# A change to a kernel

A Trainium2 kernel in raw Bass. Each change is traced through the code before it is run; then its result is given, and at the end why.

## The inputs

The reference program's inputs, by name, type and shape:

~~~text
x: float32 [8, 112, 256]
ctx_512: float32 [8, 375, 128]
mask_BxSxS_ik0: int32 [8, 112, 112]
mask_Bx1xS2_if1: int32 [8, 1, 375]
L0_xattn_Wq: float32 [256, 256]
L0_xattn_bq: float32 [256]
L0_xattn_Wk: float32 [128, 256]
L0_xattn_bk: float32 [256]
L0_xattn_Wv: float32 [128, 256]
L0_xattn_bv: float32 [256]
L0_xattn_Wo: float32 [256, 256]
L0_xattn_bo: float32 [256]
L1_xattn_Wq: float32 [256, 256]
L1_xattn_bq: float32 [256]
L1_xattn_Wk: float32 [128, 256]
L1_xattn_bk: float32 [256]
L1_xattn_Wv: float32 [128, 256]
L1_xattn_bv: float32 [256]
L1_xattn_gamma: float32 [256]
L1_xattn_beta: float32 [256]
L2_xattn_Wq: float32 [256, 256]
L2_xattn_bq: float32 [256]
L2_xattn_Wk: float32 [128, 256]
L2_xattn_bk: float32 [256]
L2_xattn_Wv: float32 [128, 256]
L2_xattn_bv: float32 [256]
L2_xattn_Wo: float32 [256, 256]
L2_xattn_bo: float32 [256]
L3_xattn_norm_g: float32 [256]
L3_xattn_norm_b: float32 [256]
L3_xattn_sa_kv: float32 [6, 256, 2048]
L3_xattn_sa_q: float32 [6, 256, 1024]
L3_xattn_sa_ow: float32 [6, 1024, 256]
L3_xattn_sa_ob: float32 [6, 256]
L3_xattn_ca_kv: float32 [6, 128, 2048]
L3_xattn_ca_q: float32 [6, 256, 1024]
L3_xattn_ca_ow: float32 [6, 1024, 256]
L3_xattn_ca_ob: float32 [6, 256]
L3_xattn_ff_w1: float32 [6, 256, 1024]
L3_xattn_ff_b1: float32 [6, 1024]
L3_xattn_ff_w2: float32 [6, 1024, 256]
L3_xattn_ff_b2: float32 [6, 256]
L3_xattn_pre_g: float32 [6, 256]
L3_xattn_pre_b: float32 [6, 256]
~~~

## The kernel

This version passes the check below. Parts that the changes do not touch are left out, as marked.

~~~python
import concourse.bass as bass
from concourse import mybir
from contextlib import ExitStack
def attention_layers(nc, x, ctx_nat, ctx_tr, self_mask, ctx_mask, front, dec, out):
    f32, f32r, i32 = mybir.dt.float32, mybir.dt.float32r, mybir.dt.int32
    ALU, ACT, AX = mybir.AluOpType, mybir.ActivationFunctionType, mybir.AxisListType
    ds = bass.ds
    B, S, E = x.shape
    _, S2, C = ctx_nat.shape
    L, _, HDIM = dec["sa_q"].shape
    P = 128
    EK = E // P
    D = 64
    H = HDIM // D
    HC = HDIM // P
    FC = dec["ff_w1"].shape[2] // P
    NB = 2
    PAIRS = B // NB
    T2 = NB * S
    KJ = 3
    KR = S2 // KJ
    G = 4
    GB = H // G
    SG = NB * GB
# ... lines 25 to 30 left out
    NU = PAIRS
    assert B == NU * NB and NU % 2 == 0
    FRONT_TR = ("proj0", "sum0")
    IN_PARTS = [(l, name) for l in range(L) for name in ("sa_v", "sa_q", "sa_k")]
    LAYER_ROUNDS = EK * len(IN_PARTS) // L
# ... lines 36 to 42 stand in the diff
    QC = {"proj0": V2, "proj1": 1 + V2, "tr0": 0, "tr1": 0}
    QC_SETS = (("proj0", "proj1"), ("tr0", "tr1"))
    QC_FILLS = HALF // 2
    Q_END = 1 + V2 + QC_FILLS + HC
    CV_FILLS = HALF // 2
    CA_OUT = Q_END + CV_FILLS
    FF_OUT = CA_OUT + 1 + FC // 2
    PROBS = 6
    ROWS = H * S
    TB = ROWS // P
    NT = NB * TB
    HALVES = 4
    HT = NT // HALVES
# ... lines 56 to 62 left out
    assert ROWS % P == 0 and TB % (HALVES // NB) == 0 and KB % PIECES == 0 and HT * P == ROWS // 2
    DUOS = SG // 2
    KEY_STEPS = {t: c for c, t in enumerate((1, 2, 3, 4, 6, 7, 9, 10))}
    QUERY_STEPS = {t: c for c, t in enumerate((14, 16, 17, 19, 21, 23, NT, NT + 2))}
    SUM_STEPS = {HT * m + t: (m, i) for m in range(HALVES - 1) for i, t in enumerate((11, 13, 15))}
    SUM_STEPS.update({NT + 4 + i: (HALVES - 1, i) for i in range(PIECES)})
    TAKE_STEPS = {HT * m + 16: m for m in range(HALVES - 2)}
    SCORE_0 = NT + 1
    END = NT + 4 + PIECES
    SUM_Q = 2
    SUM_BANKS = ("sum0", "sum1", "tr0", "tr1")
    BEFORE_SUMS = {"sum0": 1 + HALF, "sum1": 1 + HALF, "tr0": QC_FILLS, "tr1": QC_FILLS}
    MAIN = {"proj0": V2 + QC_FILLS + HC + CV_FILLS + 1 + FC // 2 + 1, "proj1": FF_OUT + 1, "score0": (SG + NT) // 2,
# ... lines 76 to 85 stand in the diff
            self.part, self.it, self.n = part, it, {}
            self.self_0 = NT if part == 2 else 0
            self.tr_0 = QC_FILLS + HALVES if part == 2 else 0
        def base(self, name):
# ... lines 90 to 93 left out
            return FRONT[name] + BETWEEN.get(name, 0) + self.it * MAIN[name]
        def at(self, name, k):
            return self.base(name) + k
        def emptied(self, name, k):
            return self.base(name) + k + 1
        def next(self, name):
            self.n[name] = self.n.get(name, 0) + 1
            return self.n[name] - 1
        def check(self):
            want = (FRONT, BETWEEN, MAIN)[self.part]
            for name, n in self.n.items():
                assert n == want[name], (name, n, want[name])
    def rounds_in(it):
        l, p = it // PAIRS, it % PAIRS
        if l == L - 1 or p * ITERATION_ROUNDS >= LAYER_ROUNDS:
            return ()
        first = LAYER_ROUNDS * (l + 1) + ITERATION_ROUNDS * p
        return tuple(range(first, first + ITERATION_ROUNDS))
# ... lines 112 to 114 left out
    with scope:
        def sb(name, shape, dt=f32):
            return scope.enter_context(nc.sbuf_tensor(name, shape, dt))
        def in_one_place(name, name_r, shape, dt=f32, dt_r=f32r):
            with nc.sbuf_tensor(name, shape, dt) as first:
                pass
            return first, sb(name_r, shape, dt_r)
        def sem(name):
            return scope.enter_context(nc.semaphore(name))
        ident = sb("ident", [P, P])
        eps = sb("eps", [S, 2, NB])
        minus_half = sb("minus_half", [S, NB])
# ... lines 127 to 140 left out
        norm = sb("norm", [P, 2, EK])
        pre = sb("pre", [P, 2, EK])
        o_bias = sb("o_bias", [S, 3, E])
        tw = sb("tw", [S, NB, E])
        stats = sb("stats", [S, NB, 6])
        mv2 = sb("mv", [S, NU, NB, 2])
        mv = mv2[:, 0]
        veps = sb("veps", [S, NU, NB])
        rstd2 = sb("rstd", [S, NU, NB])
# ... lines 150 to 161 left out
        tn, tn_next = (q_flat[0:S, n:n + NB * E].rearrange("p (b e) -> p b e", b=NB) for n in (0, FC * T2))
# ... lines 163 to 165 left out
        prob = sb("prob", [P, PROBS, G * S])
# ... lines 167 to 174 left out
        rtotal = sb("rtotal", [P, G * SG + NT])
# ... lines 176 to 180 left out
        def context_rows(m, g):
            b, first = m // (HALVES // NB), m % (HALVES // NB) * HT * P
# ... lines 183 to 205 left out
        faT = [tnT_next] + [by_chunk(kT_flat[:, u * EK * T2:(u + 1) * EK * T2]) for u in range(NU - 1)]
        fcT = [kT_flat[:, 6 * T2:7 * T2], kT_flat[:, 7 * T2:8 * T2], f1_flat[:, 8 * T2:9 * T2], low_1[:, NB * E:NB * E + T2]]
        ftw = [tw, by_batch(f2_flat[0:S, k_end:k_end + NB * E]), by_batch(low_0[0:S, 5 * E:7 * E]), by_batch(low_1[0:S, 0:NB * E])]
# ... lines 209 to 215 left out
        banks = {n: scope.enter_context(nc.psum_tensor(n, [P, 512], f32))
                 for n in ("proj0", "proj1", "score0", "score1", "tr0", "tr1", "sum0", "sum1")}
        ready = {n: sem(f"{n}_ready") for n in banks}
        taken = {n: sem(f"{n}_taken") for n in banks if "score" not in n}
        setup_ids = sem("setup_ids")
        setup_done = sem("setup_done")
        front_loaded = [sem(f"front_loaded{n}") for n in range(3)]
        rows_loaded = sem("rows_loaded")
        x_loaded = sem("x_loaded")
        fmask_loaded = sem("fmask_loaded")
        ctx_masked = sem("ctx_masked")
        ctx_loaded = sem("ctx_loaded")
        smask_loaded = sem("smask_loaded")
        cmask_loaded = sem("cmask_loaded")
        smask_used = sem("smask_used")
        cbias_written = sem("cbias_written")
        loaded = {n: sem(f"{n}_loaded") for n in
                  ("w_q", "w_k", "w_v", "first_w_q", "first_w_v", "first_w_k", "stage", "w_o", "c_q", "c_kT", "c_v", "c_o", "f_1", "f_2", "small", "sa_ob", "ca_ob")}
        dve_step = sem("dve_step")
        pool_step = sem("pool_step")
        passed = sem("passed")
# ... lines 237 to 242 stand in the diff
        rtotal_ready = sem("rtotal_ready")
        prob_ready = sem("prob_ready")
        turned = sem("turned")
        pool_passed = sem("pool_passed")
        split_ready = sem("split_ready")
        high_ready = sem("high_ready")
        tn_full_ready = sem("tn_full_ready")
        tn_high_ready = sem("tn_high_ready")
        tn_low_ready = sem("tn_low_ready")
        stage_step = sem("stage_step")
        parts_ready = sem("parts_ready")
        parts_stored = sem("parts_stored")
        stored = sem("stored")
# ... lines 256 to 261 left out
        def _(sp):
# ... lines 263 to 278 left out
            def load_pair_smask(p):
                sp.dma_start(smask[:, :, :], self_mask[ds(p * NB, NB)].rearrange("b q k -> q b k")).then_inc(smask_loaded, 16)
# ... lines 281 to 338 left out
            for n, name in enumerate(("norm_g", "norm_b")):
                sp.dma_start(norm[:, n, :], dec[name]).then_inc(rows_loaded, 16)
            load_pair_smask(0)
# ... lines 342 to 361 left out
            sp.wait_ge(ready["proj1"], Place(START).at("proj1", HC))
            load_raw(LAYER_ROUNDS)
            for it in range(L * PAIRS):
                at = Place(MAIN_LOOP, it)
                l, p = it // PAIRS, it % PAIRS
# ... lines 367 to 372 stand in the diff
                    sp.wait_ge(ready["proj1"], at.at("proj1", SA_OUT + 1))
                    load_w_o(l + 1)
# ... lines 375 to 382 stand in the diff
                for r in rounds[1:2]:
                    store_parts(r)
                    load_raw(r + 1)
                sp.wait_ge(ready["proj1"], at.at("proj1", 1 + V2 + QC_FILLS + HC // 2))
                load_ff(l)
                if it == L * PAIRS - 1:
                    break
                sp.wait_ge(ready["proj1"], at.at("proj1", CA_OUT + 1))
                load_pair_cmask(next_p)
                load_pair_ctx4(next_p)
# ... lines 393 to 401 left out
        def _(pool):
            pool.memset(ident[:, :], 0.0).then_inc(setup_ids, 1)
            pool.memset(eps[:, 0, :], 1e-5)
            pool.memset(eps[:, 1, :], 1e-6)
            pool.memset(minus_half[:, :], -0.5)
            pool.memset(cbias[:, :, :], 0.0)
            pool.memset(prob[:, :, :], 0.0)
# ... lines 409 to 416 left out
            def inverse_std(at, which, u=0):
                k = at.next("stats")
                pool.wait_ge(stats_ready, at.at("stats", k + 1))
                pool.tensor_tensor(veps[:, u], mv2[:, u, :, 1], eps[:, which, :], ALU.add).then_inc(pool_step, 1)
                pool.wait_ge(pool_step, at.at("pool", at.next("pool") + 1))
                pool.tensor_tensor(rstd2[:, u], veps[:, u], minus_half[:, :], ALU.pow).then_inc(rstd_ready, 1)
            def add_bias(bias, tw=tw):
                pool.tensor_tensor(tw[:, :, :], tw[:, :, :], bias.unsqueeze(1).broadcast_to([S, NB, E]), ALU.add)\
# ... lines 425 to 432 left out
            def load_parts(it, which, name):
                l = min(it // PAIRS, L - 1)
# ... lines 435 to 444 left out
            for u in range(NU):
                inverse_std(at, 1, u)
            for u in range(NU):
                name = FRONT_TR[u % 2]
# ... lines 449 to 454 stand in the diff
                pool.wait_ge(rtotal_ready, at.at("rtotal", k + 1))
# ... lines 456 to 463 stand in the diff
                    pool.wait_ge(ready["proj1"], at.at("proj1", HC + V2))
                    load_parts(0, "sa_v", "w_v")
            at.check()
            for l in range(L):
                for p in range(PAIRS):
                    it = l * PAIRS + p
                    at = Place(MAIN_LOOP, it)
                    rounds = rounds_in(it)
                    pool.wait_ge(loaded["sa_ob"], (l + 1) * 16)
                    pool.wait_ge(taken["proj1"], at.emptied("proj1", 0))
                    pool.tensor_tensor(tw[:, :, :], t_all[:, ds(p * NB, NB), :],
                                       o_bias[:, 0, :].unsqueeze(1).broadcast_to([S, NB, E]), ALU.add).then_inc(resid_ready, 1)
                    load_parts(it + 1, "sa_k", "w_k")
                    pool.wait_ge(ctx_masked, PAIRS)
                    whole = ctxT[:, ds(p * (NB * S2), NB * S2)].rearrange("p (b s) -> p b s", b=NB)
                    pool.tensor_copy(ctx_parts[:, 0, :, 0:S2], whole).then_inc(pool_step, 1)
                    pool.wait_ge(pool_step, at.at("pool", at.next("pool") + 1))
                    pool.sem_inc(pool_passed, 1)
                    pool.tensor_tensor(ctx_parts[:, 1, :, 0:S2], whole, ctx_parts[:, 0, :, 0:S2].bitcast(f32), ALU.subtract)\
# ... lines 483 to 489 stand in the diff
                    pool.wait_ge(ready["proj1"], at.at("proj1", SA_OUT + 1 + V2))
                    load_parts(it + 1, "sa_q", "w_q")
                    for r in rounds[1:2]:
                        parts_of_weights(r)
                    for i in range(NT):
                        row = prob[:, i % PROBS, 0:S2]
                        pool.wait_ge(rtotal_ready, at.at("rtotal", i + 1))
                        pool.tensor_tensor(row, row, rtotal[:, G * SG + i:G * SG + i + 1].broadcast_to([P, S2]),
                                           ALU.mult).then_inc(prob_ready, 1)
                    if it < L * PAIRS - 1:
                        pool.wait_ge(ready["proj1"], at.at("proj1", Q_END))
# ... lines 501 to 513 stand in the diff
        def _(pe):
            def fill(at, name):
                if name in taken:
                    pe.wait_ge(taken[name], at.emptied(name, at.next(name)))
                return banks[name]
            def done(ins, name):
                ins.then_inc(ready[name], 1)
            def transposes_of(at, a, name="proj0"):
                bank = fill(at, name)
                for k in range(EK):
                    for b in range(NB):
                        ins = pe.transpose(bank[:, k * T2 + b * S:k * T2 + (b + 1) * S], a[:, b, k * P:(k + 1) * P],
                                           ident[0:S, 0:S])
                done(ins, name)
            def project(at, name, weights, moving):
                bank = fill(at, name)
                for k, (w, m) in enumerate(zip(weights, moving)):
                    ins = pe.matmul(bank[0:w.shape[1], 0:m.shape[1]], w, m, start=k == 0, stop=k == len(weights) - 1)
                done(ins, name)
            def out_rows(at, stationary, weights, written=0, slots=("proj1",), between=None):
                counts = dict(at.n)
                for b in range(NB):
                    if between and b == 1:
                        between()
                    if b < len(slots):
                        bank, col = fill(at, slots[b]), 0
# ... lines 540 to 552 left out
            for n in range(3):
                before = at.n.get("proj1", 0)
                pe.wait_ge(front_loaded[n], 16 * FRONT_DMAS[n])
                for u in range(NU):
                    if n == 1:
                        pe.wait_ge(taken["proj1"], at.emptied("proj1", before - NU + u + 1))
                    if n == 2:
                        pe.wait_ge(tn_ready, at.at("tn", u + 1))
# ... lines 561 to 574 left out
                def front_scores(u):
                    for b in range(NB):
# ... lines 577 to 580 left out
                        if k >= NB:
                            if (k - NB) // (NU * NB) == 1:
                                pe.wait_ge(exp_ready, at.at("exp", k - NB + 1))
# ... lines 584 to 604 left out
                if n != 1:
                    for u in range(NU):
                        for b in range(NB):
                            name = f"tr{b}"
                            pe.wait_ge(prob_ready, at.at("prob", (n * NU + u) * NB + b + 1))
# ... lines 610 to 618 left out
                for u in range(NU):
                    for b in range(NB):
                        if n != 1:
                            pe.wait_ge(taken[f"tr{b}"], at.emptied(f"tr{b}", before.get(f"tr{b}", 0) + u + 1))
                        else:
                            pe.wait_ge(prob_ready, at.at("prob", (n * NU + u) * NB + b + 1))
                        project(at, f"sum{b}", [fctxN[u][:, b, j, :] for j in range(KJ)],
                                [probT[:, b, j, u * S:(u + 1) * S] for j in range(KJ)])
                for u in range(NU):
# ... lines 628 to 632 left out
                    else:
                        bank = fill(at, "proj1")
# ... lines 635 to 640 left out
                        done(ins, "proj1")
                if n != 1:
                    for u in range(NU):
                        pe.wait_ge(taken["proj0"], at.emptied("proj0", before["proj0"] + u + 1))
                        out_rows(at, [faT[u][:, e, :] for e in range(EK)], [fwo[n][:, e, :] for e in range(EK)])
# ... lines 646 to 653 stand in the diff
                cols = slice(c * P, (c + 1) * P)
                project(at, name, [w[:, n, k, cols] for n in (0, 1, 0) for k in range(EK)],
                        [m[:, k, :] for m in (high, high, low) for k in range(EK)])
            def chunked(at, w, m, chunks):
# ... lines 658 to 669 left out
            OUT_SLOTS = ("sum1", "proj1")
            def self_scores(at, duo):
                b, c = heads_of(duo)
                pe.wait_ge(negmax_ready, at.at("negmax", at.self_0 + 2 * duo))
                for n in range(G):
                    for h in range(2):
                        rows = slice(h * D, (h + 1) * D)
                        ins = pe.matmul(banks[f"score{h}"][0:S, n * S:(n + 1) * S], qT[rows, c + n, b * S:(b + 1) * S],
                                        kT[rows, c + n, b * S:(b + 1) * S], start=True, stop=True)
                        if n == G - 1:
                            done(ins, f"score{h}")
            def self_transposes(at, g):
                k = at.self_0 + g
                pe.wait_ge(prob_ready, at.at("prob", k + 1))
# ... lines 684 to 730 left out
            for l in range(L):
                for p in range(PAIRS):
                    it = l * PAIRS + p
# ... lines 734 to 737 left out
                    pe.wait_ge(taken["proj0"], at.emptied("proj0", 0))
                    pe.wait_ge(tn_high_ready, at.at("tn_high", 0))
                    pe.wait_ge(tn_low_ready, at.at("tn_high", 0))
                    pe.wait_ge(loaded["w_v"], (it + 1) * 16)
# ... lines 742 to 770 left out
                    pe.wait_ge(ctx_loaded, 16 * PAIRS + (it + 1) * (16 * CTX_DMAS))
                    pe.wait_ge(split_ready, it + 1)
                    for t in range(END):
                        if t < NT:
# ... lines 775 to 784 left out
                            high, low = (a[:, b, tile] for a in (qc_high, qc_low))
                            project(at, f"score{t % 2}", [high, high, low], [ctx_parts[:, n, b, :] for n in (0, 1, 0)])
                        if t in KEY_STEPS:
                            c = KEY_STEPS[t]
                            if c == 0:
                                pe.wait_ge(loaded["w_k"], (it + 1) * 16)
                            projected_in_parts(at, f"proj{c % 2}", w_kf_parts, tnT_next_high, tnT_next_low, c)
                        if t in QUERY_STEPS:
                            c = QUERY_STEPS[t]
                            if c == 0:
                                pe.wait_ge(loaded["w_q"], (it + 1) * 16)
                            projected_in_parts(at, f"proj{c % 2}", w_vq_parts, tnT_next_high, tnT_next_low, c)
                        if t in SUM_STEPS:
                            m, piece = SUM_STEPS[t]
                            if piece == 0:
                                pe.wait_ge(turned, at.at("turned", HT * (m + 1)))
                                sum_banks = [fill(at, name) for name in SUM_BANKS]
                            for j in range(piece * (KB // PIECES), (piece + 1) * (KB // PIECES)):
                                for g, (name, bank) in enumerate(zip(SUM_BANKS, sum_banks)):
                                    keys_of = slice(g * R, g * R + KEYS[j])
# ... lines 805 to 807 left out
                                    if j == KB - 1:
                                        done(ins, name)
# ... lines 810 to 814 left out
                    for c in range(HC):
                        if c % (HC // 2) == 0:
                            m = HALVES // NB + c // (HC // 2)
# ... lines 818 to 820 left out
                        if c % 2 == 0:
                            bank = fill(at, name)
                        for n in range(2):
                            h = 2 * c + n
                            ins = pe.matmul(bank[n * D:(n + 1) * D, c % 2 * T2:(c % 2 + 1) * T2], c_v[:, h * D:(h + 1) * D],
                                            cT[:, :, h * S:(h + 1) * S], start=True, stop=True)
                        if c % 2 == 1:
                            done(ins, name)
                    self_scores(at, 1)
                    weights("c_o")
                    out_rows(at, [oT[:, c, :] for c in range(HC)], [c_o[:, c, :] for c in range(HC)], written=2,
                             slots=OUT_SLOTS)
# ... lines 833 to 840 stand in the diff
                    emptied(at, "proj0")
                    chunked(at, f_1, tnT, (0, 1))
                    self_sums(at, 1)
                    chunked(at, f_1, tnT, (2, 3))
                    self_scores(at, 3)
                    chunked(at, f_1, tnT, range(4, FC))
                    pe.wait_ge(loaded["f_2"], (it + 1) * 16)
                    def between():
                        for g in range(4, 8):
                            self_transposes(at, g)
                            if g == 5:
                                normed(at, 2, "proj0", tn_next)
                        self_sums(at, 2)
                    out_rows(at, [hT[:, c, :] for c in range(FC)], [f_2[:, c, :] for c in range(FC)], written=1,
                             slots=OUT_SLOTS, between=between)
# ... lines 856 to 858 left out
        def _(act):
            def filled(at, name):
                act.wait_ge(ready[name], at.at(name, at.next(name) + 1))
# ... lines 862 to 873 left out
            for n in range(3):
                def front_query(u):
                    bank = filled(at, "proj0")
                    plus(fqT[u][:, 0, :], bank[:, 0:T2], fcol[:, n, 0, 0:1]).then_inc(taken["proj0"], 1)
                def front_keys(u):
                    for b in range(NB):
                        bank = filled(at, "proj0")
                        plus(fkT[u][:, b, 0, :], bank[:, 0:S2], fcol[:, n, 1, 0:1]).then_inc(taken["proj0"], 1)
# ... lines 882 to 896 left out
                for u in range(NU):
                    name = FRONT_TR[u % 2]
                    bank = filled(at, name)
                    copy(ftnT[u][:, :, :].rearrange("p k t -> p (k t)"), bank[:, 0:EK * T2]).then_inc(taken[name], 1)
# ... lines 901 to 916 left out
                if n != 1:
                    for u in range(NU):
                        bank = filled(at, "proj0")
                        plus(faT[u][:, 0, :], bank[:, 0:T2], fcol[:, n, 2, 0:1]).then_inc(taken["proj0"], 1)
            def normed(at, o, scale_bias, name, to_parts=False):
                bank = filled(at, name)
                for k in range(EK):
                    ins = act.activation(o[:, k, :], bank[:, k * T2:(k + 1) * T2], ACT.Identity,
                                         scale=scale_bias[:, 0, k:k + 1], bias=scale_bias[:, 1, k:k + 1])
                    if to_parts:
                        ins.then_inc(tn_full_ready, 1)
                if to_parts:
                    act.wait_ge(tn_full_ready, EK * at.at("tn_high", at.next("tn_high") + 1))
                    act.sem_inc(taken[name], 1)
                else:
                    ins.then_inc(taken[name], 1)
# ... lines 933 to 943 left out
            def chunk(at, o, n, func=ACT.Copy, **kw):
                bank = filled(at, "proj0")
                act.activation(o, bank[0:o.shape[0], 0:n], func, **kw).then_inc(taken["proj0"], 1)
# ... lines 947 to 955 left out
            def attended(at, duo):
                b, c = heads_of(duo)
                bank = filled(at, "sum0")
                copy(oT[:, c:c + G, b * S:(b + 1) * S], bank[:, 0:G * S].rearrange("p (n s) -> p n s", n=G))\
                    .then_inc(taken["sum0"], 1)
# ... lines 961 to 986 left out
            for l in range(L):
                for p in range(PAIRS):
# ... lines 989 to 992 left out
                    def upper_part(c):
                        name = QC_SETS[c // 2 % 2][c % 2]
                        act.wait_ge(ready[name], at.at(name, QC[name] + c // 4 + 1))
                        first = c // 2 * G + c % 2
                        copy(heads(qc_high, first), banks[name][:, 0:2 * T2].rearrange("p (n b s) -> p n b s", n=2, b=NB))\
                            .then_inc(high_ready, 1)
                    for n in range(0, HC + 2, 2):
                        if n < HC:
                            bank = filled(at, "sum0")
                            copy(qcaT[:, n, :], bank[:, 0:T2]).then_inc(taken["sum0"], 1)
# ... lines 1003 to 1005 left out
                    at.n["proj0"] += QC_FILLS
# ... lines 1007 to 1011 left out
                    for t in range(NT):
                        row = prob[:, t % PROBS, 0:S2]
                        softmax_row(at, t, row, row, -1.0, G * SG + t)
# ... lines 1015 to 1020 left out
                    queries(at, HC - 2)
                    contexts(2)
                    self_exponentials(at, 0)
                    contexts(3)
                    chunk(at, oT[:, 0:2, :].rearrange("p c t -> p (c t)"), 2 * T2)
                    self_exponentials(at, 1)
                    chunk(at, oT[:, 4:6, :].rearrange("p c t -> p (c t)"), 2 * T2)
# ... lines 1028 to 1036 stand in the diff
                            self_exponentials(at, 4, range(c, c + 2))
                        chunk(at, hT[:, c, :], T2, ACT.Relu, bias=f_b1[:, c:c + 1])
                        if c < FC // 2:
                            self_exponentials(at, 5, range(c, c + 2))
# ... lines 1041 to 1044 left out
                    normed(at, tnT_next_full, norm, "proj0", True)
                    self_probabilities(at, 6)
                    attended(at, 2)
                    assert at.n["proj0"] == MAIN["proj0"] and at.n["tr0"] == MAIN["tr0"] and at.n["sum0"] == MAIN["sum0"]
        @block.vector
        def _(dve):
            def filled(at, name):
                dve.wait_ge(ready[name], at.at(name, at.next(name) + 1))
# ... lines 1053 to 1056 left out
            def link(at, ins):
                ins.then_inc(dve_step, 1)
                linked(at)
            def linked(at):
                gate(dve_step, at.at("dve", at.next("dve") + 1))
            def plus(o, i, bias):
                return dve.tensor_scalar(o, i, bias, None, ALU.add)
            def statistics(at, a, u=0):
                for b in range(NB):
                    ins = dve.bn_stats(stats[:, b, :], a[:, b, :])
                variances(at, ins, u)
            def variances(at, ins, u=0):
                link(at, ins)
                for b in range(NB):
                    ins = dve.bn_aggr(mv2[:, u, b, :], stats[:, b, :])
                ins.then_inc(stats_ready, 1)
            def wait_rstd(at):
# ... lines 1074 to 1082 stand in the diff
            dve.wait_ge(setup_done, 1)
            at = Place(FRONT_LOOP)
            dve.wait_ge(x_loaded, 16 * NU)
            for n in range(3):
                def front_query(u):
                    bank = filled(at, "proj1")
                    plus(fqT[u][:, 1, :], bank[:, 0:T2], fcol[:, n, 0, 1:2]).then_inc(taken["proj1"], 1)
# ... lines 1090 to 1093 left out
                def columns_of(m):
                    return slice(NU * NB + KJ * m, NU * NB + KJ * (m + 1))
                def front_maxima(u):
                    for b in range(NB):
                        m = NB * u + b
                        if n != 1:
                            k = at.next(f"score{b}")
                            gate(ready[f"score{b}"], at.at(f"score{b}", k + 1))
                            dve.tensor_tensor_reduce(out=fprob[m][0:S, 0:S2], in0=banks[f"score{b}"][0:S, 0:S2], in1=cbias[0:S, b, :],
                                                     scale=-FRONT_SCALE, scalar=3.4e38, op0=ALU.add, op1=ALU.min,
                                                     accum_out=negmax[0:S, m:m + 1]).then_inc(negmax_ready, 1)
                        else:
                            bank = filled(at, f"score{b}")
                            link(at, dve.reduce_max(rtotal[0:KR, columns_of(m)],
                                                    bank[0:KR, 0:KJ * S].rearrange("p (j s) -> p j s", j=KJ), AX.X))
                            dve.tensor_scalar(negmax[0:KR, columns_of(m)], rtotal[0:KR, columns_of(m)], -FRONT_SCALE,
                                              None, ALU.mult).then_inc(negmax_ready, 1)
                def front_normalise(u):
                    wait_rstd(at)
                    for b in range(NB):
                        ins = dve.scalar_tensor_tensor(ftn[u][:, b, :], ftw[u][:, b, :], mv2[:, u, b, 0:1], fbias[0:S, 3, :],
                                                       ALU.subtract, ALU.mult)
                    link(at, ins)
                    for b in range(NB):
                        ins = dve.scalar_tensor_tensor(ftw[u][:, b, :], ftn[u][:, b, :], rstd2[:, u, b:b + 1], fbias[0:S, 4, :],
                                                       ALU.mult, ALU.add)
                    ins.then_inc(tn_ready, 1)
                def front_probabilities(u):
                    for b in range(NB):
                        m = NB * u + b
                        dve.wait_ge(exp_ready, at.at("exp", (n * NU + u) * NB + b + 1))
# ... lines 1125 to 1146 left out
                if n != 1:
                    for u in range(NU):
                        bank = filled(at, "tr1")
                        dve.tensor_copy(probT[:, 1, :, u * S:(u + 1) * S],
                                        bank[0:KR, 0:KJ * S].rearrange("p (j s) -> p j s", j=KJ)).then_inc(taken["tr1"], 1)
                for u in range(NU):
                    bank = filled(at, "sum1")
                    dve.tensor_copy(fcT[u][:, S:T2], bank[:, 0:S]).then_inc(taken["sum1"], 1)
# ... lines 1155 to 1160 left out
                if n != 1:
                    for u in range(NU):
                        bank = filled(at, "proj1")
                        plus(faT[u][:, 1, :], bank[:, 0:T2], fcol[:, n, 2, 1:2]).then_inc(taken["proj1"], 1)
                for u in range(NU):
                    if n != 1:
                        dve.wait_ge(resid_ready, at.at("resid", at.next("resid") + 1))
                    bank = filled(at, "proj1")
                    dve.tensor_tensor(t_all[:, u * NB:(u + 1) * NB, :] if n == 2 else ftw[u][:, :, :],
                                      bank[0:S, 0:NB * E].rearrange("p (b e) -> p b e", b=NB),
# ... lines 1171 to 1177 stand in the diff
                        dve.wait_ge(taken["proj1"], at.emptied("proj1", at.n["proj1"]))
                        statistics(at, ftw[u], u)
                        if u > 0:
                            front_normalise(u - 1)
# ... lines 1182 to 1184 left out
            def parts_of_normed(at, full, high, low):
                done = at.at("tn_high", at.next("tn_high") + 1)
                for k in range(EK):
                    dve.wait_ge(tn_full_ready, EK * (done - 1) + k + 1)
                    ins = dve.tensor_copy(high[:, k, :], full[:, k, :])
                ins.then_inc(tn_high_ready, 1)
                gate(tn_high_ready, done)
                dve.tensor_tensor(low[:, :, :], full[:, :, :], high[:, :, :].bitcast(f32), ALU.subtract).then_inc(tn_low_ready, 1)
            def chunk(at, o, n):
                bank = filled(at, "proj1")
                dve.tensor_copy(o, bank[0:o.shape[0], 0:n]).then_inc(taken["proj1"], 1)
            def values(at, b):
                chunk(at, v[:, b, 512:1024], 512)
            def new_smask(it):
                dve.wait_ge(smask_loaded, (it + 1) * 16)
                dve.tensor_scalar(sbias[:, :, :], smask[:, :, :], 0.0, SELF_MASKED, ALU.is_equal, ALU.mult)\
                    .then_inc(smask_used, 1)
                gate(smask_used, it + 1)
            def self_reciprocals(at, g):
                cols = slice(G * g, G * g + G)
                dve.wait_ge(exp_ready, at.at("exp", at.self_0 + g + 1))
                dve.reciprocal(rtotal[0:S, cols], total[0:S, cols]).then_inc(rtotal_ready, 1)
# ... lines 1207 to 1210 left out
            def self_maxima(at, g):
# ... lines 1212 to 1216 left out
                for h in range(G):
                    col = G * g + h
                    ins = dve.tensor_tensor_reduce(out=prob[0:S, k % PROBS, h * S:(h + 1) * S],
                                                   in0=banks[name][0:S, h * S:(h + 1) * S], in1=sbias[:, g // GB, :],
                                                   scale=-SCALE, scalar=3.4e38, op0=ALU.add, op1=ALU.min,
                                                   accum_out=negmax[0:S, col:col + 1])
                ins.then_inc(negmax_ready, 1)
            def self_probabilities(at, g):
                bank = filled(at, "tr1")
                dve.tensor_copy(probT[0:S, 1, g // 2 % 2, :], bank[0:S, 0:G * S]).then_inc(taken["tr1"], 1)
            def attended(at, duo):
                b, c = heads_of(duo)
                bank = filled(at, "sum1")
                dve.tensor_copy(oT[:, c:c + G, b * S:(b + 1) * S], bank[:, 0:G * S].rearrange("p (n s) -> p n s", n=G))\
                    .then_inc(taken["sum1"], 1)
            at = START_PLACE
# ... lines 1233 to 1237 left out
            self_maxima(at, 0)
            self_maxima(at, 1)
            for c in range(G + 1, HC, 2):
                queries(at, c)
# ... lines 1242 to 1248 stand in the diff
            normed(at, second, tn_next)
            values(at, 0)
            self_reciprocals(at, 1)
            values(at, 1)
# ... lines 1253 to 1262 left out
            attended(at, 1)
# ... lines 1264 to 1268 left out
            attended(at, 3)
            at.check()
            for l in range(L):
                for p in range(PAIRS):
                    it = l * PAIRS + p
                    at = Place(MAIN_LOOP, it)
                    next_tokens = t_all[:, ds((p + 2) % PAIRS * NB, NB), :]
                    def residual(o, with_statistics=True, between=None):
                        dve.wait_ge(resid_ready, at.at("resid", at.next("resid") + 1))
                        for b, name in enumerate(("sum1", "proj1")):
                            if between and b == 1:
                                between()
                            bank = filled(at, name)
# ... lines 1282 to 1296 stand in the diff
                    def lower_part(c):
                        name = QC_SETS[c // 2 % 2][c % 2]
                        first = c // 2 * G + c % 2
                        dve.wait_ge(high_ready, at.at("high", c + 1))
                        dve.tensor_tensor(heads(qc_low, first), banks[name][:, 0:2 * T2].rearrange("p (n b s) -> p n b s", n=2, b=NB),
                                          heads(qc_high, first).bitcast(f32), ALU.subtract).then_inc(taken[name], 1)
                    for n in range(1, HC + 3, 2):
                        if n < HC:
                            bank = filled(at, "sum1")
                            dve.tensor_copy(qcaT[:, n, :], bank[:, 0:T2]).then_inc(taken["sum1"], 1)
                        if 3 <= n < HC:
# ... lines 1308 to 1310 left out
                    at.n["tr1"] = QC_FILLS
                    def contexts(m):
                        for g, name in ((1, "sum1"), (3, "tr1")):
# ... lines 1314 to 1316 left out
                    for t in range(NT + TURN_LAG):
                        if t < NT:
                            name = f"score{t % 2}"
                            col = G * SG + t
                            gate(ready[name], at.at(name, t // 2 + 1))
                            dve.tensor_tensor_reduce(out=prob[:, t % PROBS, 0:S2], in0=banks[name][:, 0:S2],
                                                     in1=cbias[:, t // TB, :], scale=-SCALE, scalar=3.4e38,
                                                     op0=ALU.add, op1=ALU.min, accum_out=negmax[:, col:col + 1])\
                                .then_inc(negmax_ready, 1)
                        if t < 2:
                            lower_part(HC - 2 + t)
                        if 0 <= t - 1 < NT:
                            col = G * SG + t - 1
                            dve.wait_ge(exp_ready, at.at("exp", t))
                            dve.reciprocal(rtotal[:, col:col + 1], total[:, col:col + 1]).then_inc(rtotal_ready, 1)
                        if 0 <= t - TURN_LAG < NT:
# ... lines 1333 to 1337 left out
                            dve.wait_ge(prob_ready, at.at("prob", i + 1))
                            dve.transpose(pT[:, m % 2, i % HT, :], prob[:, i % PROBS, 0:S2B]).then_inc(turned, 1)
                        if KEY_STEPS.get(t, 0) % 2 == 1:
                            keys(at, KEY_STEPS[t])
                        if t < NT and QUERY_STEPS.get(t, 0) % 2 == 1:
# ... lines 1343 to 1348 left out
                    queries(at, HC - 1)
                    self_reciprocals(at, 0)
                    contexts(3)
                    chunk(at, oT[:, 2:4, :].rearrange("p c t -> p (c t)"), 2 * T2)
                    self_reciprocals(at, 1)
                    chunk(at, oT[:, 6:8, :].rearrange("p c t -> p (c t)"), 2 * T2)
                    self_maxima(at, 2)
                    self_maxima(at, 3)
# ... lines 1357 to 1363 stand in the diff
                    def hidden(c):
                        bank = filled(at, "proj1")
                        dve.tensor_scalar(hT[:, c, :], bank[:, 0:T2], f_b1[:, c:c + 1], 0.0, ALU.add, ALU.max)\
                            .then_inc(taken["proj1"], 1)
                    hidden(1)
                    self_reciprocals(at, 4)
                    attended(at, 1)
                    hidden(3)
                    self_reciprocals(at, 5)
                    self_maxima(at, 6)
                    hidden(5)
# ... lines 1375 to 1381 stand in the diff
                        self_probabilities(at, 5)
                        self_probabilities(at, 7)
# ... lines 1384 to 1390 stand in the diff
_FRONT = [["Wq", "bq", "Wk", "bk", "Wv", "bv", "Wo", "bo"], ["Wq", "bq", "Wk", "bk", "Wv", "bv", "gamma", "beta"],
          ["Wq", "bq", "Wk", "bk", "Wv", "bv", "Wo", "bo"]]
def kernel(**inputs):
    import numpy as _np
# ... lines 1395 to 1420 left out
~~~

## The check

Each version is built for the chip and then run in the instruction-level simulator with its race detector on. The run must end, and the outputs must be finite and agree with the reference within bounds. A version can fail by a data race, a semaphore race, a deadlock, NaN or inf, wrong values, a read of memory that it has not written, or a refusal by the build. The simulator fills memory that was never written with NaN and refuses most reads of bytes that still belong to an earlier tile.

## Change 1, to the kernel above

~~~diff
--- before.py
+++ after.py
@@ -36,7 +36,7 @@
     ITERATION_ROUNDS = 2
     FRONT = {"proj0": 14 * NU - 3 * NU // 2, "proj1": 14 * NU, "score0": 3 * NU, "score1": 3 * NU, "tr0": 2 * NU,
              "tr1": 2 * NU, "sum0": 3 * NU + 3 * NU // 2, "sum1": 3 * NU, "stats": NU, "tn": NU, "resid": 2 * NU, "negmax": 3 * NB * NU,
-             "exp": 3 * NB * NU, "prob": 3 * NB * NU, "rtotal": 0, "turned": 0, "dve": (4 * NB + 2) * NU, "pool": NU, "high": 0, "tn_high": 0}
+             "exp": 3 * NB * NU, "prob": 3 * NB * NU, "rtotal": 0, "turned": 0, "dve": (4 * NB + 2) * NU, "pool": NU, "high": 0, "tn_high": 0, "norm": 0}
     SELF_MASKED = -1.0e30
     HALF = HC // 2
     SA_OUT = 0
@@ -76,10 +76,10 @@
             "score1": (SG + NT) // 2, "tr0": QC_FILLS + HALVES + SG // 2, "tr1": QC_FILLS + HALVES + SG // 2,
             "sum0": 1 + HALF + HALVES + DUOS // 2, "sum1": 1 + HALF + HALVES + 1 + DUOS // 2 + 1,
             "stats": 3, "tn": 3 * NB, "resid": 3, "negmax": SG + NT, "exp": SG + NT,
-            "prob": SG + NT, "rtotal": SG + NT, "turned": NT, "dve": 3, "pool": 4, "high": HC, "tn_high": 1}
+            "prob": SG + NT, "rtotal": SG + NT, "turned": NT, "dve": 3 + NB, "norm": 3 * NB, "pool": 1 + 3 * NB, "high": HC, "tn_high": 1}
     BETWEEN = {"proj0": 2 + V2 + HC, "proj1": V2 + HC, "score0": SG // 2, "score1": SG // 2, "tr0": SG // 2, "tr1": SG // 2,
                "sum0": DUOS // 2, "sum1": DUOS // 2, "stats": 2, "tn": 2 * NB, "negmax": SG, "exp": SG, "prob": SG,
-               "rtotal": SG, "dve": 2, "pool": 2, "tn_high": 1}
+               "rtotal": SG, "dve": 2, "pool": 2 * NB, "norm": 2 * NB, "tn_high": 1}
     FRONT_LOOP, START, MAIN_LOOP = range(3)
     class Place:
         def __init__(self, part, it=0):
@@ -237,6 +237,8 @@
         stats_ready = sem("stats_ready")
         rstd_ready = sem("rstd_ready")
         tn_ready = sem("tn_ready")
+        mv_ready = sem("mv_ready")
+        deviation_ready = sem("deviation_ready")
         resid_ready = sem("resid_ready")
         negmax_ready = sem("negmax_ready")
         exp_ready = sem("exp_ready")
@@ -367,6 +369,8 @@
                 next_p = (p + 1) % PAIRS
                 new_layer = p == PAIRS - 1 and l < L - 1
                 rounds = rounds_in(it)
+                sp.wait_ge(smask_used, it + 1)
+                load_pair_smask(next_p)
                 if new_layer:
                     sp.wait_ge(resid_ready, at.at("resid", 1))
                     load_out_bias(0, "sa_ob", l + 1)
@@ -375,8 +379,6 @@
                 for r in rounds[0:1]:
                     store_parts(r)
                     load_raw(r + 1)
-                sp.wait_ge(smask_used, it + 1)
-                load_pair_smask(next_p)
                 if new_layer:
                     sp.wait_ge(resid_ready, at.at("resid", 2))
                     load_out_bias(1, "ca_ob", l + 1)
@@ -449,6 +451,13 @@
                 before = {"proj0": 9 * NU - NU, "sum0": 2 * NU + NU}[name]
                 pool.wait_ge(ready[name], at.at(name, before + u // 2 + 1))
                 add_bias(fbias[0:S, 1, :], ftw[u])
+            def inverse_deviation(at):
+                k = at.next("norm")
+                pool.wait_ge(mv_ready, at.at("norm", k + 1))
+                b = slice(k % NB, k % NB + 1)
+                pool.tensor_tensor(veps[:, 0, b], mv2[:, 0, b, 1], eps[:, 0, b], ALU.add).then_inc(pool_step, 1)
+                pool.wait_ge(pool_step, at.at("pool", at.next("pool") + 1))
+                pool.tensor_tensor(rstd2[:, 0, b], veps[:, 0, b], minus_half[:, b], ALU.pow).then_inc(deviation_ready, 1)
             def normalise_group(at, g):
                 k = at.self_0 + g
                 pr = prob[0:S, k % PROBS, :].rearrange("p (h k) -> p h k", h=G)
@@ -456,8 +465,8 @@
                 pool.tensor_tensor(pr, pr, rtotal[0:S, G * g:G * g + G].unsqueeze(2).broadcast_to([S, G, S]), ALU.mult)\
                     .then_inc(prob_ready, 1)
             at = Place(START)
-            inverse_std(at, 0)
-            inverse_std(at, 0)
+            for i in range(2 * NB):
+                inverse_deviation(at)
             for g in range(SG):
                 normalise_group(at, g)
                 if g == 2:
@@ -483,7 +492,8 @@
                         .then_inc(split_ready, 1)
                     for r in rounds[0:1]:
                         parts_of_weights(r)
-                    inverse_std(at, 0)
+                    for i in range(NB):
+                        inverse_deviation(at)
                     pool.wait_ge(tn_ready, at.at("tn", NB))
                     pool.wait_ge(loaded["ca_ob"], (l + 1) * 16)
                     add_bias(o_bias[:, 1, :])
@@ -501,13 +511,15 @@
                         load_parts(it + 2, "sa_v", "w_v")
                     for g in range(4):
                         normalise_group(at, g)
-                    inverse_std(at, 0)
+                    for i in range(NB):
+                        inverse_deviation(at)
                     pool.wait_ge(tn_ready, at.at("tn", 2 * NB))
                     pool.wait_ge(loaded["small"], (l + 1) * (16 * SMALL))
                     add_bias(o_bias[:, 2, :])
                     for g in range(4, 7):
                         normalise_group(at, g)
-                    inverse_std(at, 0)
+                    for i in range(NB):
+                        inverse_deviation(at)
                     normalise_group(at, 7)
                     at.check()
         @block.tensor
@@ -646,8 +658,13 @@
             at.check()
             pe.wait_ge(taken["proj1"], Place(START).emptied("proj1", 0))
             def normed(at, n, name, a=tn):
-                pe.wait_ge(tn_ready, at.at("tn", NB * (n + 1)))
-                transposes_of(at, a, name)
+                bank = fill(at, name)
+                for b in range(NB):
+                    pe.wait_ge(tn_ready, at.at("tn", NB * n + b + 1))
+                    for k in range(EK):
+                        ins = pe.transpose(bank[:, k * T2 + b * S:k * T2 + (b + 1) * S], a[:, b, k * P:(k + 1) * P],
+                                           ident[0:S, 0:S])
+                done(ins, name)
             def projected(at, name, w, m, c):
                 project(at, name, [w[:, k, c * P:(c + 1) * P] for k in range(EK)], [m[:, k, :] for k in range(EK)])
             def projected_in_parts(at, name, w, high, low, c):
@@ -833,8 +850,8 @@
                     self_transposes(at, 0)
                     self_transposes(at, 1)
                     self_scores(at, 2)
+                    normed(at, 1, "proj0")
                     self_sums(at, 0)
-                    normed(at, 1, "proj0")
                     self_transposes(at, 2)
                     self_transposes(at, 3)
                     pe.wait_ge(loaded["f_1"], (it + 1) * 16)
@@ -1028,9 +1045,9 @@
                     self_exponentials(at, 2)
                     self_exponentials(at, 3)
                     self_probabilities(at, 0)
-                    attended(at, 0)
                     act.wait_ge(loaded["small"], (l + 1) * (16 * SMALL))
                     normed(at, tnT, pre, "proj0")
+                    attended(at, 0)
                     self_probabilities(at, 2)
                     for c in range(0, FC, 2):
                         if c < FC // 2:
@@ -1074,9 +1091,19 @@
                 dve.wait_ge(rstd_ready, at.at("stats", at.next("stats") + 1))
             def normalise(o, a, b, u=0):
                 return dve.tensor_scalar(o, a[:, b, :], mv2[:, u, b, 0:1], rstd2[:, u, b:b + 1], ALU.subtract, ALU.mult)
-            def normed(at, a, o=tn):
-                wait_rstd(at)
+            def averages(at, ins, batches):
+                link(at, ins)
+                for b in batches:
+                    dve.bn_aggr(mv2[:, 0, b, :], stats[:, b, :]).then_inc(mv_ready, 1)
+            def both_averages(at, a):
                 for b in range(NB):
+                    ins = dve.bn_stats(stats[:, b, :], a[:, b, :])
+                averages(at, ins, range(NB))
+            def normed(at, a, o=tn, batches=range(NB)):
+                for b in batches:
+                    k = at.next("norm")
+                    dve.wait_ge(mv_ready, at.at("norm", k + 1))
+                    dve.wait_ge(deviation_ready, at.at("norm", k + 1))
                     normalise(o[:, b, :], a, b).then_inc(tn_ready, 1)
             START_PLACE = Place(START)
             first = t_all[:, 0:NB, :]
@@ -1171,7 +1198,7 @@
                                       ftw[u][:, :, :], ALU.add).then_inc(taken["proj1"], 1)
                     if n == 2 and u == 0:
                         dve.wait_ge(taken["proj1"], at.emptied("proj1", at.n["proj1"]))
-                        statistics(START_PLACE, first)
+                        both_averages(START_PLACE, first)
                     if n == 2 and u == 1:
                         normed(START_PLACE, first)
                     if n == 1:
@@ -1242,7 +1269,7 @@
             for c in range(G + 1, HC, 2):
                 keys(at, c)
             second = t_all[:, NB:2 * NB, :]
-            statistics(at, second)
+            both_averages(at, second)
             self_maxima(at, 2)
             self_maxima(at, 3)
             self_reciprocals(at, 0)
@@ -1282,15 +1309,15 @@
                             dve.tensor_tensor(o[:, b, :], bank[0:S, 0:E], tw[:, b, :], ALU.add).then_inc(taken[name], 1)
                             if with_statistics:
                                 dve.wait_ge(taken[name], at.emptied(name, at.n[name]))
-                                ins = dve.bn_stats(stats[:, b, :], o[:, b, :])
-                        if with_statistics:
-                            variances(at, ins)
+                                averages(at, dve.bn_stats(stats[:, b, :], o[:, b, :]), (b,))
+                                if b == 0:
+                                    normed(at, o, batches=(0,))
                     dve.wait_ge(cmask_loaded, (it + 1) * 16)
                     dve.tensor_scalar(cbias[:, :, :], cmask[:, :, :], 0.0, MASKED, ALU.is_equal, ALU.mult)\
                         .then_inc(cbias_written, 1)
                     gate(cbias_written, it + 1)
                     residual(tw)
-                    normed(at, tw)
+                    normed(at, tw, batches=(1,))
                     values(at, 0)
                     values(at, 1)
                     new_smask(it + 1)
@@ -1357,7 +1384,7 @@
                     self_reciprocals(at, 2)
                     residual(tw, between=lambda: self_reciprocals(at, 3))
                     self_probabilities(at, 1)
-                    normed(at, tw)
+                    normed(at, tw, batches=(1,))
                     self_maxima(at, 4)
                     self_probabilities(at, 3)
                     self_maxima(at, 5)
@@ -1375,7 +1402,7 @@
                     self_maxima(at, 7)
                     hidden(7)
                     self_reciprocals(at, 6)
-                    statistics(at, next_tokens)
+                    both_averages(at, next_tokens)
                     self_reciprocals(at, 7)
                     normed(at, next_tokens, tn_next)
                     def probabilities_of_last():
@@ -1384,7 +1411,7 @@
                         parts_of_normed(at, tnT_next_full, tnT_next_high, tnT_next_low)
                     residual(t_all[:, ds(p * NB, NB), :], False, between=probabilities_of_last)
                     attended(at, 3)
-                    assert all(at.n[k] == MAIN[k] for k in ("proj1", "tr1", "sum1", "dve", "stats", "resid"))
+                    assert all(at.n[k] == MAIN[k] for k in ("proj1", "tr1", "sum1", "dve", "resid"))
 _DECODER = ["sa_kv", "sa_q", "sa_ow", "sa_ob", "ca_kv", "ca_q", "ca_ow", "ca_ob", "ff_w1", "ff_b1", "ff_w2", "ff_b2",
             "pre_g", "pre_b", "norm_g", "norm_b"]
 _COLUMNS = ("bq", "bk", "bv", "ff_b1", "pre_g", "pre_b", "norm_g", "norm_b")
~~~

### Trace

**1. The hunks, in the diff's order.**
- `FRONT`: adds `"norm": 0`.
- `MAIN`/`BETWEEN`: `dve` 3 becomes 3 + NB; `norm` is new (3·NB and 2·NB); `pool` becomes 1 + 3·NB and 2·NB.
- New semaphores `mv_ready` and `deviation_ready`.
- SP: the `smask_used` wait and `load_pair_smask(next_p)` move to the head of the iteration.
- Pool: new `inverse_deviation`, one batch per call, on `veps`, `mv2`, `rstd2`. It replaces `inverse_std(at, 0)` at two places in START and three in MAIN.
- PE `normed`: transposes batch by batch with a `tn_ready` wait each. `normed(at, 1, "proj0")` moves ahead of `self_sums(at, 0)`.
- ACT: `attended(at, 0)` moves after `normed(at, tnT, pre, "proj0")`.
- DVE: new `averages`, `both_averages`, and `normed` with `batches`. `residual` now normalises batch 0 inside its loop.
- Call sites are adapted; `"stats"` leaves the final assert.

**2. Counts.** NB = 2.
- DVE `norm` in MAIN: two residuals give 1 + 1 each, and `normed(at, next_tokens, tn_next)` gives 2. The total is 6 = 3·NB.
- Pool calls `inverse_deviation` 2 + 2 + 2 = 6 times. With the one `ctx_parts` step, `pool` is 7 = 1 + 6.
- DVE links: 2 + 2 in the residuals and 1 in `both_averages` make 5 = 3 + NB.
- START: norm 4, pool 4, dve 2.

All agree, so `at.check()` is satisfied.

**3. Operands of `inverse_deviation`.** With `b = slice(k % NB, k % NB + 1)`, the operands `veps[:, 0, b]`, `mv2[:, 0, b, 1]`, `eps[:, 0, b]` and `minus_half[:, b]` are all [S, 1] in SBUF. Pool touches no PSUM here. The add and the pow are separated by `pool.wait_ge(pool_step, ...)`.

**4. Can a rewrite of `mv2[:, 0, b]` or `rstd2[:, 0, b]` overtake a read?**
- Before normalising batch b, DVE waits on `mv_ready` and `deviation_ready`, so Pool's read of `mv2` is complete.
- The next `bn_aggr` on that batch follows on DVE.
- Pool's next `pow` for that batch waits on the later `mv_ready`, which DVE raises after its normalise.

In START, k = 2 reuses batch 0 only once `both_averages(at, second)` has raised `mv_ready` to 3, after `normed(START_PLACE, first)`. Both directions are ordered.

**5. The moved smask load.** In iteration 0, SP waits `smask_used >= 1`. In iteration `it` it needs `it + 1`, which `new_smask(it)` supplied one iteration earlier; the printed `new_smask(it + 1)` calls fit that numbering. The START call that would give the first value lies among the left-out lines, but the unmoved code waited for the same value. DVE's later wait for `(it + 2) * 16` is fed by this load. No wait now depends on a later event.

**6. Residual 1 on DVE.** After batch 0's add and `bn_aggr`, DVE now executes `normed(at, o, batches=(0,))`, which blocks on `deviation_ready` before batch 1 drains `proj1`. Does Pool need that drain?

Pool's printed path is the `resid_ready` instruction, `load_parts(it + 1, "sa_k", "w_k")`, `ctx_masked`, the `ctx_parts` work with `parts_of_weights(r)`, then `inverse_deviation`. The one printed proj1 wait, `at.emptied("proj1", 0)`, concerns earlier fills, because DVE's own wait after draining k fills is `emptied(name, at.n[name])`. The insides of `load_parts` and `parts_of_weights` are left out. On the printed lines this first residual proceeds: Pool's i = 0 call needs `mv_ready` at norm 1, which is raised, and its i = 1 call needs norm 2, which DVE raises later.

**7. Residual 2 on DVE, with `between`.** The call is `residual(tw, between=lambda: self_reciprocals(at, 3))`. By hand:
- b = 0: `between and b == 1` is false. `sum1` is read, the add is done, then `averages(...)` for batch 0.
- Since b == 0, `normed(at, o, batches=(0,))` waits `deviation_ready` at norm 3 (local k = 2).
- b = 1: only here does `between()` run `self_reciprocals(at, 3)`.

What does Pool do before its third `inverse_deviation`? The lines are `for g in range(4): normalise_group(at, g)`, then `for i in range(NB): inverse_deviation(at)`. In `normalise_group`, `k = at.self_0 + g` with `self_0 = NT` in the main part, and `pool.wait_ge(rtotal_ready, at.at("rtotal", k + 1))`. For g = 3 that is base + NT + 4.

**8. Which `rtotal_ready` increments exist by then?** DVE's t loop gives NT. Then `self_reciprocals` 0 and 1 come after the contexts, and 2 just before the residual, making base + NT + 3. The fourth is `self_reciprocals(at, 3)`, inside `between`. The budget `"rtotal": SG + NT` is used up by NT row reciprocals and eight group reciprocals (0 to 7), so no other source can raise it.

So Pool stops at g = 3 waiting for NT + 4, and DVE stops at `deviation_ready` for norm 3. DVE raises NT + 4 only after that wait, and Pool reaches `inverse_deviation` only after g = 3. The Trainium skill's overview says each engine has its own instruction stream and they meet only through semaphores, so a blocked wait holds everything behind it on that stream. The cycle closes in iteration 0.

**9. Could it be met otherwise?** The old `residual` ran both batches and `between()` before any wait on Pool's result; the new inner `normed` is what precedes `between()`. No branch skips it, as `with_statistics` defaults to True in this call.

**10. Remaining places.**
- PE `normed(at, 1, "proj0")` now stands before `self_sums(at, 0)`. ACT's matching swap puts `normed(at, tnT, pre, "proj0")` before `attended(at, 0)`, so the consumers follow the same order.
- PE waits `tn` NB·n + b + 1 before batch b's transposes, and one `done` covers the fill.
- For n = 1 it waits tn 3, which never arrives because of step 8.
- The third residual passes False, so it has no inner normalise.

**11. Weighing.** Counts, operands and buffer reuse close. The fault is the mutual wait in the second residual: DVE needs Pool's `deviation_ready`, while Pool needs the reciprocal of group 3 that DVE issues only afterwards. It holds on every schedule of iteration 0, and no earlier fault shows in the printed lines. The forecast is a deadlock.

Verdict before the run: it deadlocks (chance of passing: 3 in 100).

### Result

The version deadlocked.

~~~text
DeadlockException: Deadlock detected!
simulate(): machine quiescent with 34 timeline(s) still parked — deadlock:
  core 0 I-178: parked on SemWait { wait: SyncWait { sync_type: semaphore, id: 166, ant_name: Some("parts_ready"), wait_mode: sem_ge_imm, wait_value: Some(9), wait_reg: None }, receive_overhead_ns: 0 }
  core 0 I-24935: parked on SemWait { wait: SyncWait { sync_type: semaphore, id: 100, ant_name: Some("proj0_ready"), wait_mode: sem_ge_imm, wait_value: Some(77), wait_reg: None }, receive_overhead_ns: 8 }
[cut]
~~~

## Trying a fix

Steps 7 and 8 found it. ACT's printed order ends at the transposes of `normed(at, 1, "proj0")`, likely its `proj0_ready` 77; `parts_ready` 9 is likely SP's next-iteration store, starved by the blocked Pool. Group 3's reciprocal must precede batch 0's deviation wait.

~~~diff
--- before.py
+++ after.py
@@ -1383,5 +1383,6 @@
                     self_maxima(at, 3)
                     self_reciprocals(at, 2)
-                    residual(tw, between=lambda: self_reciprocals(at, 3))
+                    self_reciprocals(at, 3)
+                    residual(tw)
                     self_probabilities(at, 1)
                     normed(at, tw, batches=(1,))
~~~

Group 3's exponentials need only `self_scores(at, 1)` and `self_maxima(at, 3)`, both ahead of the residual, so DVE can raise `rtotal_ready` NT + 4 and Pool can reach `inverse_deviation`. The third residual has no inner normalise, and no count changes. What remains is a fault hidden behind the first: the earlier write of `tn`, or the swapped `normed` and `attended`, meeting a left-out alias or wait. The printed orders agree, so a pass is likely. Chance of passing: 83 in 100.

The patched version passed the check.

The pass confirms that raising group 3's reciprocal before the residual breaks the cycle; it says nothing of each message reading, which rests on left-out lines, and the patched version was not run on a chip. It cures the fault and keeps the per-batch normalise. It gives up the overlap: batch 0's drain of `sum1` now waits for group 3's exponentials. "need only" is false: ACT runs `self_exponentials(at, 2)` first.

## Why change 1 failed

The rule comes from the code and the Trainium skill's overview: engines run separate streams that meet only through semaphores, so a wait must not stand ahead of an increment that the awaited engine needs first. Before the change, `residual` ran `between()` ahead of any wait on the inverse deviation, which protected these lines. A chip would hang as well.

The trace in hindsight. Steps 7 and 8 decided it, and their counts hold. One side remark in step 9 is false: the old residual ran "before any wait on Pool's result". Its first line waits `resid_ready`, which Pool raises; what it did not wait for was Pool's inverse deviation. The finding does not depend on it. Step 8 also puts `self_reciprocals` 0 after the contexts, while DVE issues it before `contexts(3)`; it still precedes the residual, so the count is unchanged. Steps 5 and 6 left START's smask and the bodies of `load_parts` and `parts_of_weights` open; the pass of the patched version, which leaves all of them alone, shows no fault there.

To carry over. When a wait on another engine is moved earlier or added, list the increments that now stand behind it on the same stream, those of a callback included, and check whether the other engine needs one of them, directly or through a third engine, before it raises the awaited semaphore.
